# A change to a kernel

A Trainium2 kernel in Tile for eight cores. Each change is traced through the code before it is run; then its result is given, and at the end why.

## The inputs

From the reference program:

~~~python
kernel_name = 'mk_seq_postln_d1_jaxref_r8_218c4b'
~~~

The reference program's inputs, by name, type and shape, before any split over the cores:

~~~text
L0_attn_x: bfloat16 [16, 256, 128]
L0_attn_ln0_w: bfloat16 [128]
L0_attn_ln0_b: bfloat16 [128]
L0_attn_ln1_w: bfloat16 [128]
L0_attn_ln1_b: bfloat16 [128]
L0_attn_ln2_w: bfloat16 [128]
L0_attn_ln2_b: bfloat16 [128]
L0_attn_time_decay: bfloat16 [128]
L0_attn_time_first: bfloat16 [128]
L0_attn_tmk: bfloat16 [128]
L0_attn_tmv: bfloat16 [128]
L0_attn_tmr: bfloat16 [128]
L0_attn_Wk: bfloat16 [128, 128]
L0_attn_Wv: bfloat16 [128, 128]
L0_attn_Wr: bfloat16 [128, 128]
L0_attn_Wo: bfloat16 [128, 128]
L0_attn_cmk: bfloat16 [128]
L0_attn_cmr: bfloat16 [128]
L0_attn_Wfk: bfloat16 [512, 128]
L0_attn_Wfr: bfloat16 [128, 128]
L0_attn_Wfv: bfloat16 [128, 512]
L0_ffn_Ws1: bfloat16 [128, 512]
L0_ffn_bs1: bfloat16 [512]
L0_ffn_Ws2: bfloat16 [256, 128]
L0_ffn_bs2: bfloat16 [128]
L0_ffn_We1: bfloat16 [12, 128, 768]
L0_ffn_be1: bfloat16 [12, 768]
L0_ffn_We2: bfloat16 [12, 384, 128]
L0_ffn_be2: bfloat16 [12, 128]
L0_ffn_Wr: bfloat16 [128, 12]
L0_ffn_br: bfloat16 [12]
~~~

## The kernel

This version passes the check below. Lines that stand in the diff are not repeated here, as marked.

~~~python
# ... lines 1 to 3 stand in the diff
from concourse.libnrt import get_dma_mask_from_physical, logical_to_physical_core_id
F32 = mybir.dt.float32
F32R = mybir.dt.float32r
# ... lines 7 to 18 stand in the diff
    nc = tc.nc
# ... lines 20 to 363 stand in the diff
~~~

## The check

Each version is built for the chip and then run in the instruction-level simulator with its race detector on. The run must end, and the outputs must be finite and agree with the reference within bounds. A version can fail by a data race, a semaphore race, a deadlock, NaN or inf, wrong values, a read of memory that it has not written, or a refusal by the build. The simulator fills memory that was never written with NaN and refuses most reads of bytes that still belong to an earlier tile. Tile gives a tile its slot at its first write; tiles of one tag take their slots in the order in which the code first writes them, while other ready work may be reordered; a deadlock over slots is found when the kernel is built.

## Change 1, to the kernel above

~~~diff
--- before.py
+++ after.py
@@ -1,3 +1,4 @@
+import contextlib
 import concourse.bass as bass
 from concourse import mybir
 from concourse.masks import make_identity
@@ -7,12 +8,11 @@
 BF16 = mybir.dt.bfloat16
 ALU = mybir.AluOpType
 AF = mybir.ActivationFunctionType
-AX = mybir.AxisListType
 ENG = mybir.EngineType
 E = 12
-HR = 384
 EPS = 1e-5
 T = 256
+GRP = 2
 def input_shard_spec():
     return {"L0_attn_x": (("core_a", "core_b", "hbm"), None, None)}
 def kernel(tc, ins, outs):
@@ -20,344 +20,391 @@
     A = lambda n: ins["L0_attn_" + n]
     M = lambda n: ins["L0_ffn_" + n]
     out = outs[0]
-    import contextlib
+    def nosync(later, earlier, why):
+        tc.add_manual_dep(later.ins, earlier.ins.name, mybir.DependencyInfo(mybir.DependencyClass.NoSync, mybir.DependencyReason.DATA), reason=why)
     with contextlib.ExitStack() as st:
         const = st.enter_context(tc.sbuf_pool(name="const", bufs=1))
-        wk = st.enter_context(tc.sbuf_pool(name="wk", bufs=2))
-        gp = st.enter_context(tc.sbuf_pool(name="gp", bufs=3))
+        gp = st.enter_context(tc.sbuf_pool(name="gp", bufs=4))
         dram = st.enter_context(tc.tile_pool(name="dram", bufs=1, space=bass.MemoryType.DRAM))
         ps = st.enter_context(tc.psum_pool(name="ps", bufs=1))
-        recv = const.tile([128, 7, 2, T], BF16, name="recv")
-        nc.gpsimd.memset(recv[:], 0.0)
+        sb = lambda name, shape, dt=F32: const.tile(shape, dt, name=name)
+        recv = [sb(f"recv{s}", [128, 7, T], BF16) for s in range(2)]
+        eps = sb("eps", [128, 1])
+        nc.vector.memset(eps[:], EPS)
+        mhalf = sb("mhalf", [128, 2])
+        nc.vector.memset(mhalf[:], -0.5)
+        c36 = sb("c36", [128, 1])
+        nc.vector.memset(c36[:], 36.0)
+        one = sb("one", [128, 1])
+        nc.vector.memset(one[:], 1.0)
+        warm = sb("warm", [128, 1])
+        nc.scalar.activation(out=warm[:], in_=eps[:], func=AF.Exp)
+        nc.scalar.activation(out=warm[:], in_=eps[:], func=AF.Ln)
         xt = []
         for s in range(2):
-            x = const.tile([128, 2, 128], BF16, name=f"x{s}")
-            nc.sync.dma_start(out=x[:], in_=A("x")[s].rearrange("(j p) c -> p j c", p=128))
+            x = sb(f"x{s}", [128, 2, 128], BF16)
+            nc.sync.dma_start(out=x[:], in_=A("x")[s].rearrange("(p j) c -> p j c", j=2))
             xt.append(x)
-        def bcast_row(name, ap, n, eng):
-            t = const.tile([128, n], BF16, name=name)
-            eng.dma_start(out=t[:], in_=ap[None, :].to_broadcast([128, n]))
-            return t
-        w0b = bcast_row("w0b", A("ln0_w"), 128, nc.scalar)
-        b0b = bcast_row("b0b", A("ln0_b"), 128, nc.scalar)
         def load(name, ap, shape, eng):
-            t = const.tile(shape, BF16, name=name)
+            t = sb(name, shape, BF16)
             eng.dma_start(out=t[:], in_=ap)
             return t
-        cols_names = ["ln1_w", "ln1_b", "tmk", "tmv", "tmr", "time_decay", "time_first", "ln2_w", "ln2_b", "cmk", "cmr"]
-        cols = const.tile([128, len(cols_names)], BF16, name="cols")
+        w0b = load("w0b", A("ln0_w")[None, :].to_broadcast([128, 128]), [128, 128], nc.scalar)
+        b0b = load("b0b", A("ln0_b")[None, :].to_broadcast([128, 128]), [128, 128], nc.scalar)
         Wk = load("Wk", A("Wk")[:, :], [128, 128], nc.sync)
         Wv = load("Wv", A("Wv")[:, :], [128, 128], nc.scalar)
-        Wr = load("Wr", A("Wr")[:, :], [128, 128], nc.sync)
-        for i, n in enumerate(cols_names[:7]):
+        Wr = load("Wr", A("Wr")[:, :], [128, 128], nc.scalar)
+        early = ["tmk", "ln1_w", "ln1_b", "time_decay", "time_first", "tmv", "tmr"]
+        late = ["ln2_w", "ln2_b", "cmk", "cmr"]
+        cols = sb("cols", [128, 11], BF16)
+        for i, n in enumerate(early):
             nc.sync.dma_start(out=cols[:, i : i + 1], in_=A(n)[:, None])
-        w127 = const.tile([E, 768], BF16, name="w127")
-        nc.gpsimd.dma_start(out=w127[:], in_=M("We1")[:, 127, :])
-        ws127 = const.tile([1, 512], BF16, name="ws127")
-        nc.gpsimd.dma_start(out=ws127[:], in_=M("Ws1")[127:128, :])
-        Wo = load("Wo", A("Wo")[:, :], [128, 128], nc.sync)
-        for i, n in enumerate(cols_names[7:]):
-            nc.sync.dma_start(out=cols[:, 7 + i : 8 + i], in_=A(n)[:, None])
-        Wfk = load("Wfk", A("Wfk").rearrange("(b p) c -> p b c", p=128), [128, 4, 128], nc.sync)
-        Wfr = load("Wfr", A("Wfr")[:, :], [128, 128], nc.sync)
-        Wfv = load("Wfv", A("Wfv")[:, :], [128, 512], nc.sync)
-        identf = const.tile([128, 128], F32, name="identf")
+        identf = sb("identf", [128, 128])
         make_identity(nc, identf[:])
-        ident = const.tile([128, 128], BF16, name="ident")
+        ident = sb("ident", [128, 128], BF16)
         nc.vector.tensor_copy(out=ident[:], in_=identf[:])
-        neg = const.tile([E, 768], BF16, name="neg")
-        nc.vector.tensor_scalar_mul(out=neg[:], in0=w127[:], scalar1=-1.0)
-        negs = const.tile([1, 512], BF16, name="negs")
-        nc.vector.tensor_scalar_mul(out=negs[:], in0=ws127[:], scalar1=-1.0)
-        dneg = dram.tile([E, 768], BF16, name="dneg")
-        dnegs = dram.tile([1, 512], BF16, name="dnegs")
-        nc.sync.dma_start(out=dneg[:], in_=neg[:])
-        nc.sync.dma_start(out=dnegs[:], in_=negs[:])
-        Wra = const.tile([128, E], BF16, name="Wra")
-        nc.sync.dma_start(out=Wra[:], in_=M("Wr")[:, :])
-        wrb = const.tile([128, E], BF16, name="wrb")
-        nc.sync.dma_start(out=wrb[:], in_=M("Wr")[127:128, :].to_broadcast([128, E]))
-        nc.vector.tensor_tensor(out=Wra[:], in0=Wra[:], in1=wrb[:], op=ALU.subtract)
-        nc.sync.dma_start(out=Wra[127:128, :], in_=M("br")[None, :])
-        Ws1 = const.tile([128, 512], BF16, name="Ws1")
-        nc.sync.dma_start(out=Ws1[:], in_=dnegs[:].to_broadcast([128, 512]))
-        nc.gpsimd.dma_start(out=Ws1[0:127, :], in_=M("Ws1")[0:127, :], accum_op=ALU.add)
-        nc.sync.dma_start(out=Ws1[127:128, :], in_=M("bs1")[None, :])
-        We1, We2 = [], []
-        Ws2 = load("Ws2", M("Ws2").rearrange("(b p) d -> p b d", p=128), [128, 2, 128], nc.sync)
-        b2 = const.tile([E + 1, 128], BF16, name="b2")
-        nc.sync.dma_start(out=b2[0:E, :], in_=M("be2")[:, :])
-        nc.sync.dma_start(out=b2[E : E + 1, :], in_=M("bs2")[None, :])
-        for e in range(E):
-            t = const.tile([128, 768], BF16, name=f"We1_{e}")
-            nc.sync.dma_start(out=t[:], in_=dneg[e : e + 1, :].to_broadcast([128, 768]))
-            nc.gpsimd.dma_start(out=t[0:127, :], in_=M("We1")[e, 0:127, :], accum_op=ALU.add)
-            nc.sync.dma_start(out=t[127:128, :], in_=M("be1")[e : e + 1, :])
-            We1.append(t)
-            We2.append(load(f"We2_{e}", M("We2")[e].rearrange("(b p) d -> p b d", p=128), [128, 3, 128], nc.sync))
-        colf = const.tile([128, 11], F32, name="colf")
-        C = {n: colf[:, i : i + 1] for i, n in enumerate(cols_names)}
-        nc.vector.tensor_copy(out=colf[:, 0:7], in_=cols[:, 0:7])
-        nc.vector.tensor_copy(out=colf[:, 7:11], in_=cols[:, 7:11])
-        om = const.tile([128, 11], F32, name="om")
-        nc.vector.tensor_scalar(out=om[:, 0:7], in0=cols[:, 0:7], scalar1=-1.0, scalar2=1.0, op0=ALU.mult, op1=ALU.add)
-        nc.vector.tensor_scalar(out=om[:, 7:11], in0=cols[:, 7:11], scalar1=-1.0, scalar2=1.0, op0=ALU.mult, op1=ALU.add)
-        OM = {n: om[:, i : i + 1] for i, n in enumerate(cols_names)}
-        wdec = const.tile([128, 1], F32, name="wdec")
+        w127 = load("w127", M("We1")[:, 127, :], [E, 768], nc.gpsimd)
+        ws127 = load("ws127", M("Ws1")[127:128, :], [1, 512], nc.gpsimd)
+        colf = sb("colf", [128, 11])
+        om = sb("om", [128, 11])
+        C = {n: colf[:, i : i + 1] for i, n in enumerate(early + late)}
+        OM = {n: om[:, i : i + 1] for i, n in enumerate(early + late)}
+        def prep_cols(a, b):
+            nc.vector.tensor_copy(out=colf[:, a:b], in_=cols[:, a:b])
+            nc.vector.tensor_scalar(out=om[:, a:b], in0=cols[:, a:b], scalar1=-1.0, scalar2=1.0, op0=ALU.mult, op1=ALU.add)
+        prep_cols(0, 7)
+        wdec = sb("wdec", [128, 1])
         nc.scalar.activation(out=wdec[:], in_=C["time_decay"], func=AF.Exp)
         nc.vector.tensor_scalar_mul(out=wdec[:], in0=wdec[:], scalar1=-1.0)
-        mhalf = const.tile([128, 2], F32, name="mhalf")
-        nc.vector.memset(mhalf[:], -0.5)
-        pt1 = ps.tile([128, 3, 128], BF16, name="pt1", tag="mm", bufs=3)
-        for i, w in enumerate((Wk, Wv, Wr)):
-            nc.tensor.transpose(pt1[:, i, :], w[:], ident[:])
         AB = {}
-        for i, n in enumerate(("tmk", "tmv", "tmr")):
-            a = const.tile([128, 128], F32R, name=f"A_{n}")
-            b = const.tile([128, 128], F32R, name=f"B_{n}")
-            nc.scalar.activation(out=a[:], in_=pt1[:, i, :], func=AF.Copy, scale=C[n])
-            nc.scalar.activation(out=b[:], in_=pt1[:, i, :], func=AF.Copy, scale=OM[n])
+        for n, w in (("tmk", Wk), ("tmv", Wv), ("tmr", Wr)):
+            pt = ps.tile([128, 128], BF16, name="pw_" + n, tag="m", bufs=2)
+            nc.tensor.transpose(pt[:], w[:], ident[:])
+            a = sb(f"A_{n}", [128, 128], F32R)
+            b = sb(f"B_{n}", [128, 128], F32R)
+            nc.scalar.activation(out=a[:], in_=pt[:], func=AF.Copy, scale=C[n])
+            nc.scalar.activation(out=b[:], in_=pt[:], func=AF.Copy, scale=OM[n])
             AB[n] = (a, b)
-        pt2 = ps.tile([128, 6, 128], BF16, name="pt2", tag="mm", bufs=3)
-        for i in range(4):
-            nc.tensor.transpose(pt2[:, i, :], Wfv[:, i * 128 : (i + 1) * 128], ident[:])
-        nc.tensor.transpose(pt2[:, 4, :], Wo[:], ident[:])
-        nc.tensor.transpose(pt2[:, 5, :], Wfr[:], ident[:])
-        WT = const.tile([128, 5, 128], F32R, name="WT")
-        nc.scalar.activation(out=WT[:], in_=pt2[:, 0:5, :], func=AF.Copy, scale=0.5)
-        frA = const.tile([128, 128], F32R, name="frA")
-        frB = const.tile([128, 128], F32R, name="frB")
-        nc.scalar.activation(out=frA[:], in_=pt2[:, 5, :], func=AF.Copy, scale=C["cmr"])
-        nc.scalar.activation(out=frB[:], in_=pt2[:, 5, :], func=AF.Copy, scale=OM["cmr"])
-        pt3 = ps.tile([128, 4, 128], BF16, name="pt3", tag="mm", bufs=3)
-        for i in range(4):
-            nc.tensor.transpose(pt3[:, i, :], Wfk[:, i, :], ident[:])
-        fkA = const.tile([128, 4, 128], F32R, name="fkA")
-        fkB = const.tile([128, 4, 128], F32R, name="fkB")
-        nc.scalar.activation(out=fkA[:], in_=pt3[:], func=AF.Copy, scale=C["cmk"])
-        nc.scalar.activation(out=fkB[:], in_=pt3[:], func=AF.Copy, scale=OM["cmk"])
-        def ln_stats(src, tag):
-            s6 = wk.tile([128, 2, 6], F32, name="s6", tag="s6" + tag)
-            mv = wk.tile([128, 2, 2], F32, name="mv", tag="mv" + tag)
-            for j in range(2):
-                nc.vector.bn_stats(out=s6[:, j, :], in_=src[:, j, :])
-            for j in range(2):
-                nc.vector.bn_aggr(out=mv[:, j, :], in_=s6[:, j, :])
-            ve = wk.tile([128, 2], F32, name="ve", tag="ve" + tag)
-            nc.vector.tensor_scalar_add(out=ve[:], in0=mv[:, :, 1], scalar1=EPS)
-            r = wk.tile([128, 2], F32, name="r", tag="r" + tag)
-            nc.gpsimd.tensor_tensor(out=r[:], in0=ve[:], in1=mhalf[:], op=ALU.pow)
-            return mv, r
-        def normalize(dst, src, mv, r, eng, n=128):
-            for j in range(2):
-                eng.tensor_scalar(out=dst[:, j, 0:n], in0=src[:, j, 0:n], scalar1=mv[:, j, 0:1], scalar2=r[:, j : j + 1], op0=ALU.subtract, op1=ALU.mult)
-        def to_channels(hn, wname, bname):
-            pt = ps.tile([128, T], F32, name="pt", tag="mm", bufs=3)
-            for j in range(2):
-                nc.tensor.transpose(pt[:, j * 128 : (j + 1) * 128], hn[:, j, :], identf[:])
-            h = wk.tile([128, T + 2], F32R, name="h")
-            nc.vector.memset(h[:, 0:2].bitcast(F32), 0.0)
-            nc.scalar.activation(out=h[:, 2 : T + 2], in_=pt[:], func=AF.Identity, scale=C[wname], bias=C[bname])
-            return h
-        st_y = [None, None]
+        FF = {}
+        def prep_ffn():
+            Wo = load("Wo", A("Wo")[:, :], [128, 128], nc.sync)
+            for i, n in enumerate(late):
+                nc.sync.dma_start(out=cols[:, 7 + i : 8 + i], in_=A(n)[:, None])
+            Wfk = load("Wfk", A("Wfk").rearrange("(b p) c -> p b c", p=128), [128, 4, 128], nc.sync)
+            Wfr = load("Wfr", A("Wfr")[:, :], [128, 128], nc.sync)
+            Wfv = load("Wfv", A("Wfv")[:, :], [128, 512], nc.sync)
+            prep_cols(7, 11)
+            pt2 = ps.tile([128, 6, 128], BF16, name="pt2", tag="m", bufs=2)
+            nc.tensor.transpose(pt2[:, 4, :], Wo[:], ident[:])
+            for i in range(4):
+                nc.tensor.transpose(pt2[:, i, :], Wfv[:, i * 128 : (i + 1) * 128], ident[:])
+            nc.tensor.transpose(pt2[:, 5, :], Wfr[:], ident[:])
+            FF["WT"] = WT = sb("WT", [128, 5, 128], F32R)
+            nc.scalar.copy(out=WT[:], in_=pt2[:, 0:5, :])
+            FF["frA"] = frA = sb("frA", [128, 128], F32R)
+            FF["frB"] = frB = sb("frB", [128, 128], F32R)
+            nc.scalar.activation(out=frA[:], in_=pt2[:, 5, :], func=AF.Copy, scale=C["cmr"])
+            nc.scalar.activation(out=frB[:], in_=pt2[:, 5, :], func=AF.Copy, scale=OM["cmr"])
+            pt3 = ps.tile([128, 4, 128], BF16, name="pt3", tag="m", bufs=2)
+            for i in range(4):
+                nc.tensor.transpose(pt3[:, i, :], Wfk[:, i, :], ident[:])
+            FF["fkA"] = fkA = sb("fkA", [128, 4, 128], F32R)
+            FF["fkB"] = fkB = sb("fkB", [128, 4, 128], F32R)
+            nc.scalar.activation(out=fkA[:], in_=pt3[:], func=AF.Copy, scale=C["cmk"])
+            nc.scalar.activation(out=fkB[:], in_=pt3[:], func=AF.Copy, scale=OM["cmk"])
+        MW = {}
+        def prep_moe():
+            neg = sb("neg", [E, 768], BF16)
+            nc.gpsimd.tensor_scalar_mul(out=neg[:], in0=w127[:], scalar1=-1.0)
+            negs = sb("negs", [1, 512], BF16)
+            nc.gpsimd.tensor_scalar_mul(out=negs[:], in0=ws127[:], scalar1=-1.0)
+            dneg = dram.tile([E, 768], BF16, name="dneg")
+            dnegs = dram.tile([1, 512], BF16, name="dnegs")
+            nc.sync.dma_start(out=dneg[:], in_=neg[:])
+            nc.sync.dma_start(out=dnegs[:], in_=negs[:])
+            Ws1 = sb("Ws1", [128, 512], BF16)
+            nc.sync.dma_start(out=Ws1[0:127, :], in_=dnegs[:].to_broadcast([127, 512]))
+            nc.gpsimd.dma_start(out=Ws1[0:127, :], in_=M("Ws1")[0:127, :], accum_op=ALU.add)
+            nc.sync.dma_start(out=Ws1[127:128, :], in_=M("bs1")[None, :])
+            Wra = sb("Wra", [128, E], BF16)
+            nc.sync.dma_start(out=Wra[:], in_=M("Wr")[:, :])
+            wrb = load("wrb", M("Wr")[127:128, :].to_broadcast([128, E]), [128, E], nc.sync)
+            nc.gpsimd.tensor_tensor(out=Wra[:], in0=Wra[:], in1=wrb[:], op=ALU.subtract)
+            nc.sync.dma_start(out=Wra[127:128, :], in_=M("br")[None, :])
+            Ws2 = load("Ws2", M("Ws2").rearrange("(b p) d -> p b d", p=128), [128, 2, 128], nc.sync)
+            b2 = sb("b2", [E + 1, 128], BF16)
+            nc.sync.dma_start(out=b2[0:E, :], in_=M("be2")[:, :])
+            nc.sync.dma_start(out=b2[E : E + 1, :], in_=M("bs2")[None, :])
+            We1, We2 = [], []
+            for g in range(E // GRP):
+                e0, e1 = g * GRP, (g + 1) * GRP
+                t = sb(f"We1_{g}", [128, GRP, 768], BF16)
+                nc.sync.dma_start(out=t[0:127], in_=dneg[e0:e1, :][None].to_broadcast([127, GRP, 768]))
+                nc.gpsimd.dma_start(out=t[0:127], in_=M("We1")[e0:e1, 0:127, :].rearrange("e d h -> d e h"), accum_op=ALU.add)
+                nc.sync.dma_start(out=t[127:128], in_=M("be1")[e0:e1, :][None])
+                w = load(f"We2_{g}", M("We2")[e0:e1].rearrange("e (b p) d -> p (e b) d", p=128), [128, GRP * 3, 128], nc.sync)
+                for i in range(GRP):
+                    We1.append(t[:, i, :])
+                    We2.append(w[:, 3 * i : 3 * i + 3, :])
+            MW.update(Ws1=Ws1, Wra=Wra, Ws2=Ws2, b2=b2, We1=We1, We2=We2)
+        state = [None, None]
         def attn(s):
+            P = lambda name, shape, dt=F32: ps.tile(shape, dt, name=name, tag=("ga"[P0.pop(0)] if s == 0 else "m"), bufs=2)
+            P0 = [i % 2 for i in range(40)]
+            W = lambda name, shape, dt=F32: sb(f"{name}_{s}", shape, dt)
+            def ln_stats(src, id, act):
+                s6 = W("s6" + id, [128, 2, 6])
+                mv = W("mv" + id, [128, 2, 2])
+                for j in range(2):
+                    nc.vector.bn_stats(out=s6[:, j, :], in_=src[:, j, :])
+                for j in range(2):
+                    nc.vector.bn_aggr(out=mv[:, j, :], in_=s6[:, j, :])
+                r = W("r" + id, [128, 2])
+                if act:
+                    lv = W("lv" + id, [128, 2])
+                    nc.scalar.activation(out=lv[:], in_=mv[:, :, 1], func=AF.Ln, bias=eps[:])
+                    nc.scalar.activation(out=r[:], in_=lv[:], func=AF.Exp, scale=-0.5)
+                else:
+                    ve = W("ve" + id, [128, 2])
+                    nc.vector.tensor_scalar_add(out=ve[:], in0=mv[:, :, 1], scalar1=EPS)
+                    nc.gpsimd.tensor_tensor(out=r[:], in0=ve[:], in1=mhalf[:], op=ALU.pow)
+                return mv, r
+            def normalize(dst, src, mv, r, eng, n=128):
+                for j in range(2):
+                    eng.tensor_scalar(out=dst[:, j, 0:n], in0=src[:, j, 0:n], scalar1=mv[:, j, 0:1], scalar2=r[:, j : j + 1], op0=ALU.subtract, op1=ALU.mult)
+            def to_channels(hn, id, wname, bname):
+                pt = P("pt" + id, [128, 2, 128])
+                for j in range(2):
+                    nc.tensor.transpose(pt[:, j, :], hn[:, j, :], identf[:])
+                h = W("h" + id, [128, T + 2], F32R)
+                nc.vector.memset(h[:, 0:2].bitcast(F32), 0.0)
+                nc.scalar.activation(out=h[:, 2 : T + 2].rearrange("c (p j) -> c j p", j=2), in_=pt[:], func=AF.Identity, scale=C[wname], bias=C[bname])
+                return h
             x = xt[s]
-            mv0, r0 = ln_stats(x, "a")
-            x0 = wk.tile([128, 2, 128], F32, name="x0")
+            mv0, r0 = ln_stats(x, "0", True)
+            x0 = W("x0", [128, 2, 128])
             for j in range(2):
                 nc.vector.scalar_tensor_tensor(out=x0[:, j, :], in0=x[:, j, :], scalar=mv0[:, j, 0:1], in1=w0b[:], op0=ALU.subtract, op1=ALU.mult)
                 nc.vector.scalar_tensor_tensor(out=x0[:, j, :], in0=x0[:, j, :], scalar=r0[:, j : j + 1], in1=b0b[:], op0=ALU.mult, op1=ALU.add)
-            mv1, r1 = ln_stats(x0, "a")
-            hn = wk.tile([128, 2, 128], F32, name="hn")
+            mv1, r1 = ln_stats(x0, "1", True)
+            hn = W("hn", [128, 2, 128])
             normalize(hn, x0, mv1, r1, nc.vector)
-            h = to_channels(hn, "ln1_w", "ln1_b")
-            pk = ps.tile([128, T], F32, name="pk", tag="mm", bufs=3)
-            pvr = ps.tile([128, 2, T], F32, name="pvr", tag="mm", bufs=3)
+            h = to_channels(hn, "1", "ln1_w", "ln1_b")
+            pk = P("pk", [128, T])
+            pvr = P("pvr", [128, 2, T])
             for dst, n in ((pk[:], "tmk"), (pvr[:, 0, :], "tmv"), (pvr[:, 1, :], "tmr")):
                 a, b = AB[n]
                 nc.tensor.matmul(dst, lhsT=a[:], rhs=h[:, 2 : T + 2], start=True, stop=False)
                 nc.tensor.matmul(dst, lhsT=b[:], rhs=h[:, 1 : T + 1], start=False, stop=True)
-            pp = wk.tile([128, T + 1], F32, name="pp")
+            pp = W("pp", [128, T + 1])
             nc.vector.memset(pp[:, 0:1], -1e38)
             nc.vector.tensor_tensor_scan(out=pp[:, 1 : T + 1], data0=wdec[:, 0:1].to_broadcast([128, T]), data1=pk[:], initial=-1e38, op0=ALU.add, op1=ALU.max)
-            d = wk.tile([128, T], F32, name="d")
+            v = W("v", [128, T])
+            nc.scalar.copy(out=v[:], in_=pvr[:, 0, :])
+            er = W("er", [128, T])
+            nc.scalar.activation(out=er[:], in_=pvr[:, 1, :], func=AF.Relu, bias=c36[:])
+            nc.scalar.activation(out=er[:], in_=er[:], func=AF.Exp, scale=-1.0, bias=c36[:])
+            nc.gpsimd.tensor_scalar_add(out=er[:], in0=er[:], scalar1=1.0)
+            d = W("d", [128, T])
             nc.vector.tensor_tensor(out=d[:], in0=pk[:], in1=pp[:, 0:T], op=ALU.subtract)
-            q = wk.tile([128, 4, T], F32, name="q")
             wd, tf = wdec[:, 0:1], C["time_first"]
+            q = W("q", [128, 4, T])
             nc.vector.tensor_scalar(out=q[:, 0, :], in0=d[:], scalar1=wd, scalar2=0.0, op0=ALU.subtract, op1=ALU.min)
-            nc.vector.tensor_scalar(out=q[:, 2, :], in0=d[:], scalar1=wd, scalar2=0.0, op0=ALU.subtract, op1=ALU.max)
-            nc.vector.tensor_scalar(out=q[:, 1, :], in0=d[:], scalar1=tf, scalar2=0.0, op0=ALU.add, op1=ALU.min)
-            nc.vector.tensor_scalar(out=q[:, 3, :], in0=d[:], scalar1=tf, scalar2=0.0, op0=ALU.add, op1=ALU.max)
-            ex = wk.tile([128, 6, T], F32, name="ex")
-            nc.scalar.activation(out=ex[:, 1:4:2, :], in_=q[:, 0:2, :], func=AF.Exp)
-            xl = nc.scalar.activation(out=ex[:, 4:6, :], in_=q[:, 2:4, :], func=AF.Exp, scale=-1.0)
-            th = wk.tile([128, T], F32, name="th")
-            nc.scalar.activation(out=th[:], in_=pvr[:, 1, :], func=AF.Tanh, scale=0.5)
-            nc.vector.tensor_tensor(out=ex[:, 0:3:2, :], in0=ex[:, 1:4:2, :], in1=pvr[:, 0:1, :].to_broadcast([128, 2, T]), op=ALU.mult)
-            ab = wk.tile([128, 2, T + 1], F32, name="ab")
+            nc.gpsimd.tensor_scalar(out=q[:, 3, :], in0=d[:], scalar1=tf, scalar2=0.0, op0=ALU.add, op1=ALU.max)
+            nc.vector.tensor_scalar(out=q[:, 1, :], in0=d[:], scalar1=wd, scalar2=0.0, op0=ALU.subtract, op1=ALU.max)
+            nc.vector.tensor_scalar(out=q[:, 2, :], in0=d[:], scalar1=tf, scalar2=0.0, op0=ALU.add, op1=ALU.min)
+            ex = W("ex", [128, 4, T])
+            for i, sc in ((0, 1.0), (1, -1.0), (2, 1.0), (3, -1.0)):
+                nc.scalar.activation(out=ex[:, i, :], in_=q[:, i, :], func=AF.Exp, scale=sc)
+            ab = W("ab", [128, 2, T + 1])
             nc.vector.memset(ab[:, :, 0:1], 0.0)
-            for i in range(2):
-                nc.vector.tensor_tensor_scan(out=ab[:, i, 1 : T + 1], data0=ex[:, 4, :], data1=ex[:, i, :], initial=0.0, op0=ALU.mult, op1=ALU.add)
-            nd = wk.tile([128, 2, T], F32, name="nd")
-            nc.vector.tensor_tensor(out=nd[:], in0=ab[:, :, 0:T], in1=ex[:, 5:6, :].to_broadcast([128, 2, T]), op=ALU.mult)
-            nc.vector.tensor_tensor(out=nd[:], in0=nd[:], in1=ex[:, 2:4, :], op=ALU.add)
-            rec = wk.tile([128, T], F32, name="rec")
-            nc.vector.reciprocal(out=rec[:], in_=nd[:, 1, :])
-            nc.vector.scalar_tensor_tensor(out=nd[:, 0, :], in0=th[:], scalar=1.0, in1=nd[:, 0, :], op0=ALU.add, op1=ALU.mult)
-            sat = wk.tile([128, T], F32R, name="sat")
-            nc.vector.tensor_tensor(out=sat[:], in0=nd[:, 0, :], in1=rec[:], op=ALU.mult)
-            po = ps.tile([128, 2, 128], F32, name="po", tag="mm", bufs=3)
-            for j in range(2):
-                nc.tensor.matmul(po[:, j, :], lhsT=sat[:, j * 128 : (j + 1) * 128], rhs=WT[:, 4, :], start=True, stop=True)
-            x1 = wk.tile([128, 2, 128], F32, name="x1")
-            nc.vector.tensor_tensor(out=x1[:], in0=po[:], in1=x0[:], op=ALU.add)
-            xx = wk.tile([128, 2, 128], F32, name="xx")
-            nc.gpsimd.tensor_tensor(out=xx[:], in0=x1[:], in1=x[:], op=ALU.add)
-            mv2, r2 = ln_stats(x1, "a")
-            hn2 = wk.tile([128, 2, 128], F32, name="hn2")
+            ev = W("ev", [128, T])
+            nc.vector.tensor_tensor(out=ev[:], in0=ex[:, 0, :], in1=v[:], op=ALU.mult)
+            nc.vector.tensor_tensor_scan(out=ab[:, 1, 1 : T + 1], data0=ex[:, 1, :], data1=ex[:, 0, :], initial=0.0, op0=ALU.mult, op1=ALU.add)
+            e2v = W("e2v", [128, T])
+            nc.gpsimd.tensor_tensor(out=e2v[:], in0=ex[:, 2, :], in1=v[:], op=ALU.mult)
+            den = W("den", [128, T])
+            nc.vector.tensor_tensor(out=den[:], in0=ab[:, 1, 0:T], in1=ex[:, 3, :], op=ALU.mult)
+            nc.vector.tensor_tensor(out=den[:], in0=den[:], in1=ex[:, 2, :], op=ALU.add)
+            nc.vector.tensor_tensor(out=den[:], in0=den[:], in1=er[:], op=ALU.mult)
+            ld = W("ld", [128, T])
+            nc.scalar.activation(out=ld[:], in_=den[:], func=AF.Ln)
+            rec = W("rec", [128, T])
+            xl = nc.scalar.activation(out=rec[:], in_=ld[:], func=AF.Exp, scale=-1.0)
+            nc.vector.tensor_tensor_scan(out=ab[:, 0, 1 : T + 1], data0=ex[:, 1, :], data1=ev[:], initial=0.0, op0=ALU.mult, op1=ALU.add)
+            num = W("num", [128, T])
+            nc.vector.tensor_tensor(out=num[:], in0=ab[:, 0, 0:T], in1=ex[:, 3, :], op=ALU.mult)
+            nc.vector.tensor_tensor(out=num[:], in0=num[:], in1=e2v[:], op=ALU.add)
+            sat = W("sat", [128, 2, 128], F32R)
+            nc.vector.tensor_tensor(out=sat[:].rearrange("c j p -> c p j"), in0=num[:].rearrange("c (p j) -> c p j", j=2), in1=rec[:].rearrange("c (p j) -> c p j", j=2), op=ALU.mult)
+            if s == 0:
+                prep_ffn()
+            WT = FF["WT"]
+            x1 = P("x1", [128, 2, 128])
+            for j in range(2):
+                nc.tensor.matmul(x1[:, j, :], lhsT=identf[:], rhs=x0[:, j, :], start=j == 0, stop=False, skip_group_check=True)
+            for j in range(2):
+                nc.tensor.matmul(x1[:, j, :], lhsT=sat[:, j, :], rhs=WT[:, 4, :], start=False, stop=j == 1, skip_group_check=True)
+            mv2, r2 = ln_stats(x1, "2", s == 0)
+            hn2 = W("hn2", [128, 2, 128])
             normalize(hn2, x1, mv2, r2, nc.vector)
-            h2 = to_channels(hn2, "ln2_w", "ln2_b")
-            kf = wk.tile([128, 4, T], F32R, name="kf")
-            rl = wk.tile([128, 4, T], F32, name="rl")
+            xx = W("xx", [128, 2, 128])
+            nc.vector.tensor_tensor(out=xx[:], in0=x1[:], in1=x[:], op=ALU.add)
+            h2 = to_channels(hn2, "2", "ln2_w", "ln2_b")
+            jp = lambda ap: ap.rearrange("c (p j) -> c j p", j=2)
+            kf = W("kf", [128, 4, T], F32R)
+            rl = W("rl", [128, 4, T])
             for hb in range(2):
-                pf = ps.tile([128, 2, T], F32, name="pf", tag="mm", bufs=3)
+                pf = P(f"pf{hb}", [128, 2, T])
                 for i in range(2):
                     b = hb * 2 + i
-                    nc.tensor.matmul(pf[:, i, :], lhsT=fkA[:, b, :], rhs=h2[:, 2 : T + 2], start=True, stop=False)
-                    nc.tensor.matmul(pf[:, i, :], lhsT=fkB[:, b, :], rhs=h2[:, 1 : T + 1], start=False, stop=True)
+                    nc.tensor.matmul(pf[:, i, :], lhsT=FF["fkA"][:, b, :], rhs=jp(h2[:, 2 : T + 2]), start=True, stop=False)
+                    nc.tensor.matmul(pf[:, i, :], lhsT=FF["fkB"][:, b, :], rhs=jp(h2[:, 1 : T + 1]), start=False, stop=True)
                 nc.scalar.activation(out=rl[:, hb * 2 : hb * 2 + 2, :], in_=pf[:], func=AF.Relu)
                 nc.vector.tensor_tensor(out=kf[:, hb * 2 : hb * 2 + 2, :], in0=pf[:], in1=rl[:, hb * 2 : hb * 2 + 2, :], op=ALU.mult)
-            prr = ps.tile([128, 2, 128], F32, name="prr", tag="mm", bufs=3)
-            for j in range(2):
-                nc.tensor.matmul(prr[:, j, :], lhsT=h2[:, 2 + j * 128 : 2 + (j + 1) * 128], rhs=frA[:], start=True, stop=False)
-                nc.tensor.matmul(prr[:, j, :], lhsT=h2[:, 1 + j * 128 : 1 + (j + 1) * 128], rhs=frB[:], start=False, stop=True)
-            th2 = wk.tile([128, 2, 128], F32, name="th2")
-            nc.scalar.activation(out=th2[:], in_=prr[:], func=AF.Tanh, scale=0.5)
-            pkv = ps.tile([128, 2, 128], F32, name="pkv", tag="mm", bufs=3)
+            prr = P("prr", [128, 2, 128])
+            for j in range(2):
+                nc.tensor.matmul(prr[:, j, :], lhsT=h2[:, 2 + j : T + 2 : 2], rhs=FF["frA"][:], start=True, stop=False)
+                nc.tensor.matmul(prr[:, j, :], lhsT=h2[:, 1 + j : T + 1 : 2], rhs=FF["frB"][:], start=False, stop=True)
+            sg = W("sg", [128, 2, 128])
+            if s == 0:
+                nc.scalar.activation(out=sg[:], in_=prr[:], func=AF.Relu, bias=c36[:])
+                nc.scalar.activation(out=sg[:], in_=sg[:], func=AF.Exp, scale=-1.0, bias=c36[:])
+                nc.scalar.activation(out=sg[:], in_=sg[:], func=AF.Ln, bias=one[:])
+                nc.scalar.activation(out=sg[:], in_=sg[:], func=AF.Exp, scale=-1.0)
+            else:
+                nc.scalar.activation(out=sg[:], in_=prr[:], func=AF.Tanh, scale=0.5)
+                nc.gpsimd.tensor_scalar(out=sg[:], in0=sg[:], scalar1=0.5, scalar2=0.5, op0=ALU.mult, op1=ALU.add)
+            pkv = P("pkv", [128, 2, 128])
             for j in range(2):
                 for b in range(4):
                     nc.tensor.matmul(pkv[:, j, :], lhsT=kf[:, b, j * 128 : (j + 1) * 128], rhs=WT[:, b, :], start=b == 0, stop=b == 3)
-            sm = wk.tile([128, 2, 128], F32, name="sm")
-            nc.vector.scalar_tensor_tensor(out=sm[:], in0=th2[:], scalar=1.0, in1=pkv[:], op0=ALU.add, op1=ALU.mult)
+            sm = W("sm", [128, 2, 128])
+            nc.vector.tensor_tensor(out=sm[:], in0=pkv[:], in1=sg[:], op=ALU.mult)
             nc.vector.tensor_tensor(out=sm[:], in0=sm[:], in1=xx[:], op=ALU.add)
-            mv3, r3 = ln_stats(sm, "a")
-            ya = wk.tile([128, 2, 128], BF16, name="ya")
+            mv3, r3 = ln_stats(sm, "3", s == 0)
+            ya = W("ya", [128, 2, 128], BF16)
             nc.gpsimd.memset(ya[:, :, 127:128], 1.0)
             normalize(ya, sm, mv3, r3, nc.vector, 127)
-            yr = wk.tile([128, 2, 128], F32, name="yr")
+            if s == 0:
+                prep_moe()
+            pyt = P("pyt", [128, T], BF16)
+            for j in range(2):
+                nc.tensor.transpose(pyt[:, j * 128 : (j + 1) * 128], ya[:, j, :], ident[:])
+            yT = W("yT", [128, T], BF16)
+            nc.scalar.copy(out=yT[:], in_=pyt[:])
+            pl = P("pl", [128, 2, E])
+            for j in range(2):
+                nc.tensor.matmul(pl[:, j, :], lhsT=yT[:, j * 128 : (j + 1) * 128], rhs=MW["Wra"][:], start=True, stop=True)
+            m8 = W("m8", [128, 2, 8])
+            for j in range(2):
+                nc.vector.max(out=m8[:, j, :], in_=pl[:, j, :])
+            s12 = W("s12", [128, 2, 1])
+            nc.vector.tensor_tensor(out=s12[:], in0=m8[:, :, 0:1], in1=m8[:, :, 1:2], op=ALU.add)
+            z = W("z", [128, 2, E])
+            nc.vector.scalar_tensor_tensor(out=z[:], in0=pl[:], scalar=2.0, in1=s12[:].to_broadcast([128, 2, E]), op0=ALU.mult, op1=ALU.subtract)
+            tz = W("tz", [128, 2, E])
+            t1 = nc.scalar.activation(out=tz[:], in_=z[:], func=AF.Tanh, scale=1.0 / 3.0)
+            ge = W("ge", [128, 2, E])
+            for j in range(2):
+                nc.vector.tensor_scalar(out=ge[:, j, :], in0=pl[:, j, :], scalar1=m8[:, j, 1:2], scalar2=0.5, op0=ALU.is_ge, op1=ALU.mult)
+            w13 = W("w13", [128, 2, E + 1], BF16)
+            nc.gpsimd.memset(w13[:, :, E : E + 1], 1.0)
+            nc.vector.scalar_tensor_tensor(out=w13[:, :, 0:E], in0=tz[:], scalar=1.0, in1=ge[:], op0=ALU.add, op1=ALU.mult)
+            pwt = P("pwt", [E + 1, T], BF16)
+            for j in range(2):
+                nc.tensor.transpose(pwt[:, j * 128 : (j + 1) * 128], w13[:, j, :], ident[:])
+            wT = W("wT", [E + 1, T], BF16)
+            nc.vector.tensor_copy(out=wT[:], in_=pwt[:])
+            dw = dram.tile([E, T], BF16, name=f"dw{s}")
+            nc.sync.dma_start(out=dw[:], in_=wT[0:E, :])
+            wbc = W("wbc", [128, E, T], BF16)
+            nc.sync.dma_start(out=wbc[:], in_=dw[:][None].to_broadcast([128, E, T]))
+            yr = W("yr", [128, 2, 128])
             normalize(yr, sm, mv3, r3, nc.gpsimd)
-            pyt = ps.tile([128, T], BF16, name="pyt", tag="mm", bufs=3)
-            for j in range(2):
-                nc.tensor.transpose(pyt[:, j * 128 : (j + 1) * 128], ya[:, j, :], ident[:])
-            yT = wk.tile([128, T], BF16, name="yT")
-            nc.scalar.copy(out=yT[:], in_=pyt[:])
-            pl = ps.tile([128, 2, E], F32, name="pl", tag="mm", bufs=3)
-            for j in range(2):
-                nc.tensor.matmul(pl[:, j, :], lhsT=yT[:, j * 128 : (j + 1) * 128], rhs=Wra[:], start=True, stop=True)
-            lg = wk.tile([128, 2, E], F32, name="lg")
-            nc.vector.tensor_copy(out=lg[:], in_=pl[:])
-            m8 = wk.tile([128, 2, 8], F32, name="m8")
-            for j in range(2):
-                nc.vector.max(out=m8[:, j, :], in_=lg[:, j, :])
-            dm = wk.tile([128, 2], F32, name="dm")
-            nc.vector.tensor_tensor(out=dm[:], in0=m8[:, :, 0], in1=m8[:, :, 1], op=ALU.subtract)
-            tw = wk.tile([128, 2], F32, name="tw")
-            nc.scalar.activation(out=tw[:], in_=dm[:], func=AF.Tanh, scale=0.5 / 1.5)
-            w12 = wk.tile([128, 2, 2], F32, name="w12")
-            nc.vector.tensor_scalar(out=w12[:, 0, :], in0=tw[:], scalar1=0.5, scalar2=0.5, op0=ALU.mult, op1=ALU.add)
-            nc.vector.tensor_scalar(out=w12[:, 1, :], in0=tw[:], scalar1=-0.5, scalar2=0.5, op0=ALU.mult, op1=ALU.add)
-            wa = wk.tile([128, 2, E], F32, name="wa")
-            wb = wk.tile([128, 2, E], F32, name="wb")
-            for j in range(2):
-                nc.vector.tensor_scalar(out=wa[:, j, :], in0=lg[:, j, :], scalar1=m8[:, j, 0:1], scalar2=w12[:, 0, j : j + 1], op0=ALU.is_equal, op1=ALU.mult)
-                nc.vector.tensor_scalar(out=wb[:, j, :], in0=lg[:, j, :], scalar1=m8[:, j, 1:2], scalar2=w12[:, 1, j : j + 1], op0=ALU.is_equal, op1=ALU.mult)
-            w13 = wk.tile([128, 2, E + 1], BF16, name="w13")
-            nc.gpsimd.memset(w13[:, :, E : E + 1], 1.0)
-            nc.vector.tensor_tensor(out=w13[:, :, 0:E], in0=wa[:], in1=wb[:], op=ALU.add)
-            pwt = ps.tile([E + 1, T], BF16, name="pwt", tag="mm", bufs=3)
-            for j in range(2):
-                nc.tensor.transpose(pwt[:, j * 128 : (j + 1) * 128], w13[:, j, :], ident[:])
-            wT = wk.tile([E + 1, T], BF16, name="wT")
-            nc.vector.tensor_copy(out=wT[:], in_=pwt[:])
-            st_y[s] = dict(yT=yT, yr=yr, w13=w13, wT=wT, xl=xl)
-        def moe(s, after):
-            y = st_y[s]
-            yT, w13 = y["yT"], y["w13"]
-            acc = ps.tile([128, 2, 128], F32, name="acc", tag="acc", bufs=1)
-            for j in range(2):
-                nc.tensor.matmul(acc[:, j, :], lhsT=y["wT"][:, j * 128 : (j + 1) * 128], rhs=b2[:], start=j == 0, stop=False, skip_group_check=True)
-            blocks = [(-1, b) for b in range(2)]
-            for e in range(E):
-                blocks += [(e, b) for b in range(3)]
+            state[s] = dict(yT=yT, yr=yr, w13=w13, wT=wT, wbc=wbc, xl=xl, t1=t1)
+        def moe(s):
+            y = state[s]
+            yT = y["yT"]
+            acc = ps.tile([128, 2, 128], F32, name=f"acc{s}", tag="acc", bufs=2)
+            for j in range(2):
+                nc.tensor.matmul(acc[:, j, :], lhsT=y["wT"][:, j * 128 : (j + 1) * 128], rhs=MW["b2"][:], start=j == 0, stop=False, skip_group_check=True)
+            blocks = [(-1, b) for b in range(2)] + [(e, b) for e in range(E) for b in range(3)]
             xs = {}
             def need_xs(p):
-                if p in xs:
-                    return
-                pw = ps.tile([128, 2, 2, 128], F32, name="pw", tag="mm", bufs=3)
-                for i in range(2):
-                    for j in range(2):
-                        nc.tensor.matmul(pw[:, i, j, :], lhsT=w13[:, j, 2 * p + i : 2 * p + i + 1].to_broadcast([128, 128]), rhs=ident[:], start=True, stop=True)
-                t = gp.tile([128, 2, T], BF16, name="xs")
-                nc.vector.tensor_tensor(out=t[:], in0=pw[:].rearrange("p a b c -> p a (b c)"), in1=yT[:, None, :].to_broadcast([128, 2, T]), op=ALU.mult)
-                xs[p] = t
+                if p not in xs:
+                    t = sb(f"xs{s}_{p}", [128, 2, T], BF16)
+                    eng = nc.vector if p == 0 else nc.gpsimd
+                    eng.tensor_tensor(out=t[:], in0=y["wbc"][:, 2 * p : 2 * p + 2, :], in1=yT[:, None, :].to_broadcast([128, 2, T]), op=ALU.mult)
+                    xs[p] = t
+                return xs[p]
             n_units = len(blocks) // 2
             for u in range(n_units):
                 blk = blocks[2 * u : 2 * u + 2]
                 pg = ps.tile([128, 2, T], F32, name="pg", tag="g", bufs=2)
                 pa = ps.tile([128, 2, T], F32, name="pa", tag="a", bufs=2)
                 for i, (e, b) in enumerate(blk):
-                    W, half = (Ws1, 256) if e < 0 else (We1[e], 384)
+                    W, half = (MW["Ws1"], 256) if e < 0 else (MW["We1"][e], 384)
                     nc.tensor.matmul(pg[:, i, :], lhsT=W[:, half + b * 128 : half + (b + 1) * 128], rhs=yT[:], start=True, stop=True)
                 for i, (e, b) in enumerate(blk):
-                    if e >= 0:
-                        need_xs(e // 2)
-                    W = Ws1 if e < 0 else We1[e]
-                    rhs = yT[:] if e < 0 else xs[e // 2][:, e % 2, :]
+                    W = MW["Ws1"] if e < 0 else MW["We1"][e]
+                    rhs = yT[:] if e < 0 else need_xs(e // 2)[:, e % 2, :]
                     nc.tensor.matmul(pa[:, i, :], lhsT=W[:, b * 128 : (b + 1) * 128], rhs=rhs, start=True, stop=True)
-                gl = gp.tile([128, 2, T], BF16, name="gl")
+                gl = gp.tile([128, 2, T], BF16, name="gl", bufs=8)
                 g = nc.scalar.activation(out=gl[:], in_=pg[:], func=AF.Gelu)
-                if u == 0 and after is not None:
-                    tc.add_manual_dep(g.ins, after.ins.name, mybir.DependencyInfo(mybir.DependencyClass.NoSync, mybir.DependencyReason.DATA), reason="act tables")
+                if u == 0 and s == 0:
+                    nosync(g, state[1]["xl"], "activation tables")
                 act = gp.tile([128, 2, T], BF16, name="act")
                 nc.vector.tensor_tensor(out=act[:], in0=pa[:], in1=gl[:], op=ALU.mult)
+                if u == 4:
+                    for j in range(2):
+                        nc.tensor.matmul(acc[:, j, :], lhsT=identf[:], rhs=y["yr"][:, j, :], start=False, stop=False, skip_group_check=True)
                 last = u == n_units - 1
                 for i, (e, b) in enumerate(blk):
-                    W2 = Ws2[:, b, :] if e < 0 else We2[e][:, b, :]
+                    W2 = MW["Ws2"][:, b, :] if e < 0 else MW["We2"][e][:, b, :]
                     for j in range(2):
                         nc.tensor.matmul(acc[:, j, :], lhsT=act[:, i, j * 128 : (j + 1) * 128], rhs=W2, start=False, stop=last and i == 1, skip_group_check=True)
-            s2 = wk.tile([128, 2, 128], F32, name="s2")
-            nc.vector.tensor_tensor(out=s2[:], in0=acc[:], in1=y["yr"][:], op=ALU.add)
-            mv, r = ln_stats(s2, "f")
-            o = const.tile([128, 2, 128], BF16, name=f"o{s}")
-            normalize(o, s2, mv, r, nc.vector)
+            s6 = sb(f"fs6_{s}", [128, 2, 6])
+            mv = sb(f"fmv_{s}", [128, 2, 2])
+            for j in range(2):
+                nc.vector.bn_stats(out=s6[:, j, :], in_=acc[:, j, :])
+            for j in range(2):
+                nc.vector.bn_aggr(out=mv[:, j, :], in_=s6[:, j, :])
+            ve = sb(f"fve_{s}", [128, 2])
+            nc.vector.tensor_scalar_add(out=ve[:], in0=mv[:, :, 1], scalar1=EPS)
+            r = sb(f"fr_{s}", [128, 2])
+            nc.gpsimd.tensor_tensor(out=r[:], in0=ve[:], in1=mhalf[:], op=ALU.pow)
+            o = sb(f"o{s}", [128, 2, 128], BF16)
+            for j in range(2):
+                nc.vector.tensor_scalar(out=o[:, j, :], in0=acc[:, j, :], scalar1=mv[:, j, 0:1], scalar2=r[:, j : j + 1], op0=ALU.subtract, op1=ALU.mult)
             return o
         def root_mask(arm, rank):
             base = arm.logical - arm.logical % 8
             src = logical_to_physical_core_id(base + rank, arm.node_id_4)
             dst = logical_to_physical_core_id(base, arm.node_id_4)
             return get_dma_mask_from_physical(src, dst)
-        ov = out.rearrange("(r s) (j p) c -> r s p j c", s=2, p=128)
+        ov = out.rearrange("(r s) (p j) c -> s p r (j c)", s=2, j=2)
         attn(0)
         attn(1)
-        with tc.collective(replica_groups=[list(range(8))], shared_outs=[recv[:]], sems=2) as cc:
+        nosync(state[0]["t1"], state[1]["xl"], "activation tables")
+        with tc.collective(replica_groups=[list(range(8))], shared_outs=[r[:] for r in recv], sems=2) as cc:
             for s in range(2):
-                o = moe(s, st_y[1]["xl"] if s == 0 else None)
-                nc.sync.dma_start(out=ov[0, s], in_=o[:])
+                o = moe(s)
+                flat = o[:].rearrange("p j c -> p (j c)")
+                nc.sync.dma_start(out=ov[s, :, 0, :], in_=flat)
                 for arm in tc.SwitchCoreId([ENG.Pool], n=128):
                     rank = arm.logical % 8
                     root_phys = logical_to_physical_core_id(arm.logical - rank, arm.node_id_4)
                     if rank == 0:
-                        cc.wait_entry_barrier(synchronizes=[recv[:, :, s, :]])
-                        cc.wait_inc(cc.sems[s], sum(root_mask(arm, r).bit_count() for r in range(1, 8)), acquire=[recv[:, :, s, :]])
+                        cc.wait_entry_barrier(synchronizes=[recv[s][:]])
+                        cc.wait_inc(cc.sems[s], sum(root_mask(arm, r).bit_count() for r in range(1, 8)), acquire=[recv[s][:]])
                     else:
-                        mask = root_mask(arm, rank)
                         cc.remote_dma(
-                            recv[:, rank - 1, s, :],
-                            o[:].rearrange("p j c -> p (j c)"),
+                            recv[s][:, rank - 1, :],
+                            flat,
                             remote_sem=cc.sems[s],
                             pid=root_phys % 8,
                             routing_id=arm.pa.rid,
-                            dma_engine_mask=mask,
+                            dma_engine_mask=root_mask(arm, rank),
                         )
-                for rk in range(1, 8):
-                    nc.sync.dma_start(out=ov[rk, s], in_=recv[:, rk - 1, s, :].rearrange("p (j c) -> p j c", j=2))
+                nc.sync.dma_start(out=ov[s, :, 1:8, :], in_=recv[s][:])
~~~

### Trace

1. Hunks in order.
 - Imports: `contextlib` moves up; `AX` and `HR` go; `GRP = 2` and `nosync` arrive.
 - Pools: `wk` goes, `gp` has bufs 4, and `sb` puts almost everything in `const`.
 - `recv` becomes two tiles [128, 7, 256] BF16, and `nc.gpsimd.memset(recv[:], 0.0)` is removed.
 - Token layout changes from `(j p)` to `(p j)`.
 - Weight preparation moves into `prep_ffn` and `prep_moe`; `We1` is grouped by two experts.
 - `attn` takes PSUM tags "g"/"a" for s = 0 and "m" for s = 1; the attention sigmoid and reciprocal use Exp/Ln.
 - Router weights travel through DRAM `dw` into `wbc`; `yr` is added in PSUM.
 - The output is stored by one DMA per shard for rows 1 to 7.

2. Names. Do the many `sb` tiles collide? The earlier `load` also used one local `t` with `name=name` in a bufs=1 pool, and all its tiles were live together, so the name keeps slots apart. `x0_0` differs from `x0`, and `xs0_0` from both. `P` reads `P0` at call time, after its definition. `prep_moe` runs inside `attn(0)` before `MW["Wra"]` is read; `prep_ffn` runs before `FF["WT"]`. Names resolve.

3. SBUF. Weights, constants and `recv` take about 58 KB per partition (We1 18432, We2 9216, recv 7168). One shard of attention takes about 47 KB (q, ex, kf, rl 4096 each, wbc 6144); six `xs` add 6144. Two shards come to about 109 KB. `gp` holds gl 8 x 1024 and act 4 x 1024. The sum is near 180 KB against about 208 KiB, which leaves ample room.

4. PSUM tags m, g, a, acc have two slots each: eight banks. Can a slot cycle form? In `attn(0)`, pt1 is g, pk a, pvr g, x1 a, pt2 g, pf0 a, pf1 g, prr a, pkv g, pyt a, pl g, pwt a. pt2 needs pt1's slot, freed by the `h` activation; pf0 needs pk's, freed by the scan and `d`. In `attn(1)` on "m", pvr waits for pt1 and pf0 waits for x1, whose readers (`bn_stats`, `normalize`, `xx`) do not need pf0. Last, pwt waits for pyt, freed by the `yT` copy. Each release precedes its need.

5. Does `nosync(state[0]["t1"], state[1]["xl"], ...)` close a cycle? `xl` of shard 1 depends on its own statistics, tag "m" tiles and the `AB` weights. The "m" tiles ahead are pw_* and those of `prep_ffn`. Nothing there needs `t1` of shard 0. The argument order is that of the former `add_manual_dep`.

6. Accumulation in `x1`: `start=j == 0` on the first identity matmul clears the bank's bits, as the Trainium skill's PSUM page says of `first_mm`. j = 1 then overwrites clear columns, and the two `sat` matmuls add. `acc` works the same way from `b2`, and the `yr` matmul at u = 4 lies before the last unit, 18. The groups are sound.

7. Layout. `(p j)` puts token 2p+j in x[p, j]. `h[:, 2 : T + 2].rearrange("c (p j) -> c j p", j=2)` restores time order; `sat` splits it back. For prr, j = 1, `1 + j : T + 1 : 2` covers columns 2 to 256, 128 of them, the previous token. The output view `s p r (j c)` matches.

8. Arithmetic. `er` is exp(-max(r, -36)) plus 1, so den·er is finite and positive. At t = 0, d is about 1e38, ex[1] and ex[3] are 0, ex[2] is 1, and den is 1: Ln gets no zero. The dropped 0.5 in `WT` matches a true sigmoid. Router: z for the top logit is m1 - m2, tanh(z/3) equals the former tanh(0.5·dm/1.5), and `ge` keeps the top two. Values agree.

9. Engines. GpSimd operands `d`, `er`, `q`, `ex`, `v`, `sm`, `wbc` and `yT` lie in SBUF. VectorE pairs one PSUM input with an SBUF one (`pl` with `s12`, `pkv` with `sg`). `We1` row 127 is loaded apart; the accumulate DMA covers 0:127 after the broadcast into the same bytes, which Tile orders.

10. Who writes `recv[s]` before `nc.sync.dma_start(out=ov[s, :, 1:8, :], in_=recv[s][:])`? On rank 0 the seven peers do, and `cc.wait_inc(..., acquire=[recv[s][:]])` covers them; slots 0 to 6 are filled. Does the read sit inside the rank 0 arm? It does not: it stands after the `for arm` loop, so all eight cores execute it.

11. Take rank 3. Its arm runs only `cc.remote_dma(recv[s][:, 2, :], flat, ..., pid=root_phys % 8, ...)`, which writes the root's SBUF. No peer targets rank 3, because every `pid` names the root. Formerly the memset gave these bytes zero on every core. Now nothing in the printed code writes them, and a const tile has no other producer. Seven cores therefore read 128 x 7 x 256 never-written elements, filled with NaN.

12. Does a line close this? `shared_outs=[r[:] for r in recv]` declares the tiles but supplies no data; the Trainium skill does not say that it fills them. The store has no rank condition. Rank 0 alone is clean.

13. Forecast: the arithmetic, slots, layout and ordering should hold. The fault met first should be the unconditional read of `recv[s]` on ranks 1 to 7, certain on every schedule, a read of unwritten memory. The remaining doubt is whether such a plain copy is refused on cores whose result rows carried only zeros before.

Verdict before the run: it reads memory that it has not written, or goes out of bounds (chance of passing: 38 in 100).

### Result

The version read memory that it had not written, or went out of bounds.

~~~text
concourse.bass_interp.WorkerFailure: Worker process crashed during simulation: 5 (exit code 1)
Worker 5 raised RuntimeError: Attempt to read data for sbuf tensor recv0_105 (id: 6) accessed memory that's uninitialized
~~~

## Trying a fix

Step 11 found it: the message's `recv0_105` is `recv[0]`, read on Worker 5 by the `ov[s, :, 1:8, :]` store that every core runs. Removing `nc.gpsimd.memset(recv[:], 0.0)` set it off. Both new tiles need their zeros back before the collective starts.

~~~diff
--- before.py
+++ after.py
@@ -30,4 +30,6 @@
         sb = lambda name, shape, dt=F32: const.tile(shape, dt, name=name)
         recv = [sb(f"recv{s}", [128, 7, T], BF16) for s in range(2)]
+        for rv in recv:
+            nc.gpsimd.memset(rv[:], 0.0)
         eps = sb("eps", [128, 1])
         nc.vector.memset(eps[:], EPS)
~~~

Each memset covers all 7 x 256 elements per partition of its tile, so the stores of both shards read zeros where no peer writes. No space is added. On rank 0 the collective, with `shared_outs=[r[:] for r in recv]`, has to order the memset before the peers' writes, as it did for the single tile. The doubt left is a second fault that the early stop hid, in the collective's ordering or in the rewritten arithmetic. Chance of passing: 83 in 100.

The patched version passed the check.

The run confirms that the zeros cure the read and that no second fault shows in the simulator; the patched version was not run on a chip. Nothing of the change is given up except the removal of the fill. The root's own fill is not needed for this read, since its peers write all seven slots, but the patch keeps it on every core, as before the change. The fill of `recv[1]` was not tested alone.

## Why change 1 failed

The rule that decides the case comes from the stated check: a version can fail by a read of memory that it has not written, and the message shows that a plain copy counts as one. Before the change the stores to rows 1 to 7 were equally unconditional, and the fill of the whole buffer protected them on the cores that only send. The zeros define those rows; they do not turn them into results.

On a chip, ranks 1 to 7 would likely store stale SBUF bytes into rows 1 to 7 of their own `out`. The root's rows come from its peers. Whether anyone uses the other cores' rows is not printed, so harm there stays unsettled.

The trace in hindsight. Steps 10 and 11 decided it and hold: the store stands outside the rank 0 arm, and no push targets a non-root core. Recounts agree: 2 x 7 x 256 x 2 = 7168 bytes for `recv`, (2 + 36) / 2 = 19 units, so the last is 18, and 128 columns from 2 to 256 for `prr`. The message settles step 13's doubt: the plain copy is refused, even on a core that formerly held zeros. The pass of the patched version agrees with the overall findings of steps 4 to 8 on deadlock, slots and values, though it tests none of their details alone. On step 12, the message shows that `shared_outs` did not fill the tile.

To carry over. When a change removes a fill of a receive buffer, list for every rank who writes those bytes before each read outside the rank arms. A store run by all cores needs a producer on the cores that only send.
